# A change to a kernel

A Trainium2 kernel in raw Bass. Each change is traced through the code before it is run; then its result is given, and at the end why.

## The inputs

From the reference program:

~~~python
kernel_name = 'mk_decoder_preln_d4_seqx_r8_a0a6e4'
~~~

The reference program's inputs, by name, type and shape:

~~~text
x: float32 [16, 128, 128]
ctx_1024: float32 [16, 128, 128]
fside_SxS2_0: float32 [128, 128]
L0_attn_W_attn: float32 [128, 384]
L0_attn_W_proj: float32 [128, 128]
L0_xattn_ifgate_w: float32 [16, 384]
L0_xattn_ifgate_b: float32 [16]
L0_xattn_outnorm_w: float32 [128]
L0_ffn_w_gate: float32 [128, 8]
L0_ffn_w_noise: float32 [128, 8]
L0_ffn_Wd: float32 [8, 128, 64]
L0_ffn_bd: float32 [8, 64]
L0_ffn_Wu: float32 [8, 64, 128]
L0_ffn_bu: float32 [8, 128]
L1_attn_rotation_params: float32 [16, 8]
L1_attn_entangle_params: float32 [16, 8]
L1_xattn_ln_g: float32 [128]
L1_xattn_ln_b: float32 [128]
L1_xattn_cln_g: float32 [128]
L1_xattn_cln_b: float32 [128]
L1_xattn_Wq: float32 [128, 1024]
L1_xattn_Wkv: float32 [128, 128]
L1_xattn_Wo: float32 [1024, 128]
L1_xattn_Wff1: float32 [128, 1024]
L1_xattn_Wff2: float32 [512, 128]
L1_ffn_W1: float32 [512, 128]
L1_ffn_b1: float32 [512]
L1_ffn_W2: float32 [128, 512]
L1_ffn_b2: float32 [128]
L1_ffn_scale: float32 []
L2_attn_W_in: float32 [128, 512]
L2_attn_conv_w: float32 [256, 1, 4]
L2_attn_conv_b: float32 [256]
L2_attn_W_x: float32 [256, 96]
L2_attn_W_dt: float32 [64, 256]
L2_attn_b_dt: float32 [256]
L2_attn_A_log: float32 [256, 16]
L2_attn_D_param: float32 [256]
L2_attn_W_out: float32 [256, 128]
L2_xattn_W_q: float32 [128, 1024]
L2_xattn_W_k: float32 [128, 1024]
L2_xattn_W_v: float32 [128, 1024]
L2_xattn_W_out: float32 [1024, 128]
L2_xattn_b_out: float32 [128]
L2_ffn_w_gate: float32 [352, 128]
L2_ffn_w_up: float32 [352, 128]
L2_ffn_w_down: float32 [128, 352]
L3_attn_Wq: float32 [128, 512]
L3_attn_bq: float32 [512]
L3_attn_Wk: float32 [128, 512]
L3_attn_bk: float32 [512]
L3_attn_Wv: float32 [128, 512]
L3_attn_bv: float32 [512]
L3_attn_Wo: float32 [512, 128]
L3_attn_bo: float32 [128]
L3_attn_alpha: float32 [8, 64]
L3_attn_aug_param: float32 [1, 8, 64]
L3_attn_ln_scale: float32 [128]
L3_attn_ln_bias: float32 [128]
L3_xattn_w: float32 [1, 1, 128]
L3_xattn_u: float32 [1, 1, 128]
L3_ffn_gate_w: float32 [14, 128]
L3_ffn_w1: float32 [14, 128, 256]
L3_ffn_b1: float32 [14, 256]
L3_ffn_w2: float32 [14, 256, 128]
L3_ffn_b2: float32 [14, 128]
~~~

## The kernel

This version passes the check below. Parts that the changes do not touch are left out, as marked.

~~~python
from contextlib import ExitStack
import numpy as np
import concourse.bass as bass
from concourse import mybir
from concourse.alu_op_type import AluOpType as ALU
F32 = mybir.dt.float32
BF16 = mybir.dt.bfloat16
I32 = mybir.dt.int32
ACT = mybir.ActivationFunctionType
AX = mybir.AxisListType
P = 128
NB = 16
D = 128
QUAD = 4
NQ = NB // QUAD
TOK = NB * P
QT = QUAD * P
# ... lines 18 to 28 stand in the diff
    "l2_mamba": dict(w_in=(128, 512), conv_w=(128, 8), conv_b=(128, 2), w_x=(128, 192), w_dt=(64, 256),
                     b_dt=(128, 2), a_log=(128, 32), d_skip=(128, 2), w_out=(128, 256)),
    "l2_xattn": dict(wq=(128, 1024), wk=(128, 1024), wv=(128, 1024), wo=(128, 1024), b_out=(1, 128), bias=(128, 128)),
    "l2_ffn": dict(wg=(128, 384), wu=(128, 384), wd=(128, 352)),
    "l3_attn": dict(wq=(128, 512), wk=(128, 512), wv=(128, 512), bq=(128, 4), bk=(128, 4), bv=(128, 4),
                    wo=(128, 512), bo=(1, 128), alpha=(128, 4), aug=(128, 4), ln_scale=(128, 128),
# ... lines 35 to 39 left out
def spans(group):
    at, out = 0, {}
    for name, (rows, cols) in LAYOUT[group].items():
# ... lines 43 to 47 left out
def after(eng, sem, value):
    if whole(value) and value <= 0:
        return
    eng.wait_ge(sem, value)
def heads4(ap):
    return ap.rearrange("p (h k) -> p h k", h=4)
def along(ap, shape):
    return ap.unsqueeze(len(ap.shape)).broadcast_to(shape)
def bodies(eng, body):
    body(0, 0)
    with eng.Fori(0, NB // 2 - 1) as i:
        body(i, 1)
        body(i, 2)
    body(0, NB - 1)
    body(0, NB)
class Scope:
    def __init__(self, nc, G, tag):
        self.nc, self.G, self.tag, self.stack, self.sems = nc, G, tag, ExitStack(), []
# ... lines 66 to 71 left out
    def sb(self, name, shape, dt=F32):
        return self.stack.enter_context(self.nc.sbuf_tensor(f"{self.tag}_{name}", shape, dt))
    def sem(self, name):
        handle = self.nc.alloc_semaphore(f"{self.tag}_{name}")
        self.sems.append(handle)
        return handle
# ... lines 78 to 88 left out
    def __init__(self, eng, sem, base=0):
        self.eng, self.sem, self.base, self.n = eng, sem, base, 0
# ... lines 91 to 105 left out
    stats, own, ready = s.sem("stats"), s.sem("stats_own"), s.sem("var_ready")
# ... lines 107 to 120 left out
def layernorm(nc, G, tag, weights, src=None, rows=True, outT=None, eps=1e-5, gT=None, bT=None, also=None, fetch=None):
    src = src or (lambda b: G.x[:, b, :])
    outT = G.xnT if outT is None else outT
    spent, G.spent = G.spent, []
    for handle in G.cleared:
        nc.release_semaphore(handle)
    G.cleared = []
    with Scope(nc, G, f"ln_{tag}") as s:
        mean, ve, var_ready, rs, stats_of = row_stats(nc, s, src, eps)
        xq = s.sb("xq", [P, 2, QUAD, D])
        rstd, normed, turned, stored, copied = (
            s.sem(n) for n in ("rstd", "normed", "turned", "stored", "copied"))
# ... lines 133 to 143 left out
        def _(dve):
            stats_of(dve)
            dve.wait_ge(rstd, 1)
            with dve.Fori(0, NQ // 2) as i:
                for k in range(2):
                    q = 2 * i + k
                    dve.wait_ge(turned, 2 * i)
                    if rows:
                        dve.wait_ge(copied, 2 * i)
                    for j in range(QUAD):
# ... lines 154 to 158 left out
                        nc.vector.tensor_scalar(dst, view, mean[:, bass.ds(b, 1)], rs[:, bass.ds(b, 1)],
                                                ALU.subtract, ALU.mult).then_inc(normed, 1)
# ... lines 161 to 164 left out
        def _(pool):
# ... lines 166 to 169 left out
            with pool.Fori(0, NQ // 2) as i:
                for k in range(2):
                    q = 2 * i + k
                    pool.wait_ge(normed, QUAD * (q + 1))
                    nc.gpsimd.tensor_copy(G.xn[:, bass.ds(q * QUAD, QUAD), :], xq[:, k, :, :]).then_inc(copied, 1)
        @block.tensor
        def _(pe):
            with pe.Fori(0, NQ // 2) as i:
                for k in range(2):
                    q = 2 * i + k
                    pe.wait_ge(normed, QUAD * (q + 1))
                    pe.wait_ge(stored, 2 * i)
                    for j in range(QUAD):
                        mm = nc.tensor.transpose(G.ps[:, k, j * P:(j + 1) * P], xq[:, k, j, :], G.c["ident"])
                    mm.then_inc(turned, 1)
        @block.scalar
        def _(act):
            with act.Fori(0, NQ // 2) as i:
                for k in range(2):
                    q = 2 * i + k
                    act.wait_ge(turned, q + 1)
                    dst = outT[:, bass.ds(q * QUAD, QUAD), :]
                    bank = heads4(G.ps[:, k, :])
                    if gT is None:
                        nc.scalar.copy(dst, bank).then_inc(stored, 1)
# ... lines 195 to 210 stand in the diff
    with Scope(nc, G, cfg.tag) as s:
        q_sb = s.sb("q", [P, 2, cfg.q_cols])
# ... lines 213 to 220 stand in the diff
        recip = s.sb("recip", [P, 16])
        if wide:
            o_sb = G.xn[:, 0:8, :].rearrange("p c k -> p (c k)")
            oT = G.xn[:, 8:16, :]
# ... lines 225 to 238 stand in the diff
            for hg in range(HG):
                t = b * HG + hg
                live = lambda u: not whole(u) or 0 <= u < n_steps
                yield hg, t, live
        block = s.block()
        @block.tensor
# ... lines 245 to 271 stand in the diff
                if hg == 0:
                    after(pe, normed, b)
                for g in range(4):
                    h = 4 * hg + g
                    if cfg.v_cols == 0:
                        v = G.xn[:, b, h * dv:(h + 1) * dv]
                    elif cfg.v_cols == 64:
                        v = v_sb[:, slot, :]
                    else:
                        v = v_sb[:, slot, h * dv:(h + 1) * dv]
                    mm = nc.tensor.matmul(O[:, h * dv:(h + 1) * dv], probsT[:, hg % 2, g * P:(g + 1) * P], v,
# ... lines 283 to 291 stand in the diff
                    for c in range(4):
                        mm = nc.tensor.matmul(bank[:, c * P:(c + 1) * P], w[:, (c0 + c) * P:(c0 + c + 1) * P],
                                              tokens[:, b, :], start=True, stop=True)
                elif name == "kv":
                    nc.tensor.matmul(bank[:, 0:P], cfg.w["k"], cfg.kvT[:, b, :], start=True, stop=True)
                    pe.wait_ge(src_ready, b + 1)
                    mm = nc.tensor.matmul(bank[:, P:P + dv], src[:, slot, :], cfg.w["v"], start=True, stop=True)
                else:
                    c0, n_cols = (0, P) if name == "v" else (512 * int(name[1]), 512)
                    pe.wait_ge(src_ready, b + 1)
# ... lines 302 to 318 stand in the diff
                                              start=c == 0, stop=c == chunks - 1 and cfg.b_out is None)
# ... lines 320 to 385 stand in the diff
            def body(i, k):
                b, slot = 2 * i + k, k % 2
                for hg, t, live in steps(i, k):
# ... lines 389 to 402 stand in the diff
                        dve.wait_ge(own, b)
                        if n_end:
                            after(dve, e_made, n_end * (b - 1))
                        for half in range(2 if wide else 1):
                            hs = 8 if wide else 16
                            sl = slice(half * 512, half * 512 + hs * dv)
                            ins = nc.vector.tensor_tensor(
                                o_sb[:, sl].rearrange("p (h d) -> p h d", d=dv),
                                O[:, sl].rearrange("p (h d) -> p h d", d=dv),
                                along(recip[:, half * 8:half * 8 + hs], [P, hs, dv]), ALU.mult)
                        ins.then_inc(normed, 1)
                        if not n_end:
# ... lines 415 to 422 stand in the diff
        @block.scalar
        def _(act):
# ... lines 425 to 497 stand in the diff
        cnT = s.sb("cnT", [P, NB, P])
        context = G.ctx1[:].rearrange("p b (h d) -> p b h d", h=8)
        layernorm(nc, G, "l1_xattn", "l1_xattn")
        layernorm(nc, G, "l1_xattn_x", None, src=lambda b: G.xn[:, b, :], rows=False, gT=w["ln_g"], bT=w["ln_b"])
# ... lines 502 to 511 stand in the diff
    with Scope(nc, G, "swiglu") as s:
        gate = s.sb("gate", [P, 2, QT])
        hidden = s.sb("hidden", [P, CH, QT])
        made, gated, multiplied, out_made, added = (s.sem(n) for n in ("made", "gated", "multiplied", "out_made", "added"))
        block = s.block()
        @block.tensor
        def _(pe):
            with pe.Fori(0, NQ) as q:
                tokens = G.xnT[:, bass.ds(q * QUAD, QUAD), :]
# ... lines 521 to 530 left out
                pe.wait_ge(added, q)
# ... lines 532 to 547 left out
        def _(dve):
            with dve.Fori(0, NQ) as q:
# ... lines 550 to 556 left out
                nc.vector.tensor_tensor(x, x, heads4(G.ps[:, 4, :]), ALU.add).then_inc(added, 1)
def l1_ffn(nc, G):
# ... lines 559 to 561 left out
    with Scope(nc, G, "l1_ffn") as s:
# ... lines 563 to 569 left out
        zeroed, shifted, staged, low1, low2, w1_set, w2_set, h_made, gelued, out_made, added = (
            s.sem(n) for n in ("zeroed", "shifted", "staged", "low1", "low2", "w1_set", "w2_set", "h_made", "gelued",
# ... lines 572 to 623 left out
        def _(dve):
            def body(i, k):
# ... lines 626 to 630 left out
                    nc.vector.scalar_tensor_tensor(w1[:, slot, :], G.ps[:, 0, :], w["scale"], w["w1"], ALU.mult,
                                                   ALU.add).then_inc(w1_set, 1)
                    dve.wait_ge(low2, b + 1)
                    after(dve, out_made, b - 1)
                    nc.vector.scalar_tensor_tensor(w2[:, slot, :], G.ps[:, 1, :], w["scale"], w["w2"], ALU.mult,
                                                   ALU.add).then_inc(w2_set, 1)
                if before:
                    dve.wait_ge(out_made, b)
                    nc.vector.tensor_tensor(G.x[:, b - 1, :], G.x[:, b - 1, :], G.ps[:, 4, 0:P], ALU.add)                      .then_inc(added, 1)
            bodies(dve, body)
        @block.scalar
        def _(act):
            def body(i, k):
# ... lines 644 to 648 left out
                for c in range(4):
                    ins = nc.scalar.activation(hT[:, slot, c * P:(c + 1) * P], G.ps[:, 2 + slot, c * P:(c + 1) * P],
                                               ACT.Gelu, bias=w["b1"][:, c:c + 1])
                ins.then_inc(gelued, 1)
            bodies(act, body)
def l2_xattn(nc, G):
    w = G.w["l2_xattn"]
    with Scope(nc, G, "l2_xattn_in") as s:
        bias = s.sb("bias", [P, 16, P])
        own = s.sem("own")
        def prepare(dve):
            for h in range(16):
# ... lines 661 to 672 stand in the diff
        link.note(nc.vector.max(top8[:, b, :], logits[:, b, :]))
    link.catch()
    second = along(top8[:, :, 1], [P, NB, n])
    same, rank, more, keep = (work[:, j, :, :] for j in range(4))
# ... lines 677 to 691 left out
def l0_moe(nc, G):
    w = G.w["l0_moe"]
    E, CH = 8, 4
    layernorm(nc, G, "l0_moe", "l0_moe", rows=False)
    with Scope(nc, G, "l0_moe") as s:
# ... lines 697 to 706 left out
        (scored, own, shifted, exped, gates_set, turned, gatesT_set, staged, made, relued, multiplied, out_made,
         added) = (s.sem(n) for n in ("scored", "own", "shifted", "exped", "gates_set", "turned", "gatesT_set",
# ... lines 709 to 711 left out
        def _(pe):
            for b in range(NB):
                mm = nc.tensor.matmul(G.ps[:, 0, b * E:(b + 1) * E], G.xnT[:, b, :], w["wg"], start=True, stop=True)
            mm.then_inc(scored, 1)
            pe.wait_ge(gates_set, 1)
            for b in range(NB):
                mm = nc.tensor.transpose(G.ps[0:E, 4 + b // 4, (b % 4) * P:(b % 4 + 1) * P], gates[:, b, :], G.c["ident"])
            mm.then_inc(turned, 1)
# ... lines 720 to 730 left out
                        nc.tensor.matmul(G.ps[:, 2 * (c % 2) + 1, :], G.c["sel_e"][:, c * P:(c + 1) * P],
                                         gatesT[:, bass.ds(q * QUAD, QUAD), :], start=True, stop=True).then_inc(made, 1)
# ... lines 733 to 791 left out
def l0_mlstm(nc, G):
    w = G.w["l0_mlstm"]
    H, DH, CAP = 8, 16, 15.0
    W = DH + 1
    layernorm(nc, G, "l0_mlstm", "l0_mlstm", rows=False)
    with Scope(nc, G, "l0_mlstm") as s:
        k_sb = s.sb("k", [64, 2, 512])
        q_sb = s.sb("q", [64, 2, 512])
# ... lines 800 to 808 left out
        decay = s.sb("decay", [P, 2, 512])
# ... lines 810 to 843 left out
                mm = nc.tensor.transpose(G.ps[:, 2, b * H:(b + 1) * H], a_row[:, b * P:(b + 1) * P], G.c["ident"][0:H, 0:H])
# ... lines 845 to 852 left out
            def project(b):
                pe.wait_ge(q_set, b) if not whole(b) or b else None
                for j in range(4):
                    mm = nc.tensor.matmul(G.ps[0:64, 6, j * P:(j + 1) * P], G.c["sel16"][:, j * 64:(j + 1) * 64],
                                          G.xnT[:, b, :], start=True, stop=True)
                mm.then_inc(q_made, 1)
            def times_v(b, step, slot):
                t = 2 * b + step
                pe.wait_ge(multiplied, t + 1)
                if step == 0:
                    after(pe, o_read, b - 1)
                for g in range(4):
                    h = 4 * step + g
                    mm = nc.tensor.matmul(G.ps[:, 4 + slot, h * W:(h + 1) * W], weights[:, step, g * P:(g + 1) * P],
                                          G.ctx1[:, b, h * W:(h + 1) * W], start=True, stop=True)
                mm.then_inc(summed, 1)
# ... lines 869 to 948 left out
            link(nc.vector.tensor_tensor_scan(cs[:], G.c["keep"], gate_f[:], 0.0, ALU.mult, ALU.add))
            link(nc.vector.scalar_tensor_tensor(a_row[:], gate_i[:], CAP, cs[:], ALU.mult, ALU.add))
            flat = neg_m[:].rearrange("h b t -> h (b t)")
            link(nc.vector.tensor_tensor_scan(flat, G.c["drop"], a_row[:], 0.0, ALU.add, ALU.max))
# ... lines 953 to 995 left out
def l2_mamba(nc, G):
    w = G.w["l2_mamba"]
    R, NS, PAD = 64, 16, 3
    layernorm(nc, G, "l2_mamba", "l2_mamba", rows=False, fetch="l3_moe")
    with Scope(nc, G, "l2_mamba") as s:
        A = s.sb("A", [P, 2, NS])
# ... lines 1002 to 1049 left out
                        mm = nc.tensor.matmul(G.ps[:, bank, :], G.c["ident"][R:R + 32, row:row + 1].broadcast_to([32, P]),
                                              xd[R:R + 32, :], start=True, stop=True)
# ... lines 1052 to 1058 left out
                        nc.tensor.matmul(G.ps[:, 4 + half, :], G.c["ident"], hc[:, half, :], start=n == 0,
                                         stop=n == NS - 1).then_inc(y_summed, 1)
# ... lines 1061 to 1179 left out
    scale, inverse = (m[:, 0:n] for m in small)
    blocks = lambda a: a.rearrange("p (n k) -> p n k", k=FP4)
    link(v.tensor_reduce(scale, src, AX.X, ALU.max, apply_absolute_value=True))
# ... lines 1183 to 1197 left out
    I = 352
# ... lines 1199 to 1262 left out
                    mm = nc.tensor.transpose(G.ps[:, 0, j * P:(j + 1) * P], xq[:, j, :], G.c["ident"])
# ... lines 1264 to 1273 left out
                def turn(j):
                    pe.wait_ge(h_copied, QUAD * q + max(j - 1, 0))
                    for c, (lo, rows) in enumerate(CH):
                        mm = nc.tensor.transpose(G.ps[0:rows, (5, 7)[j % 2], c * P:(c + 1) * P], hid[:, j, lo:lo + rows],
                                                 G.c["ident"])
                    mm.then_inc(h_turned, 1)
# ... lines 1280 to 1312 left out
def l3_attn(nc, G):
    w = G.w["l3_attn"]
    H, DH, CH = 8, 64, 4
    layernorm(nc, G, "l3_attn", "l3_attn", rows=False)
    with Scope(nc, G, "l3_attn") as s:
        decay = s.sb("decay", [P, CH])
        rest = s.sb("rest", [P, CH])
        rest_bv = s.sb("rest_bv", [P, CH])
        keep = s.sb("keep", [P, CH, QUAD, P])
        q_sb = s.sb("q", [P, CH, QT])
        qk = s.sb("qk", [P, CH, QT])
        s_row = s.sb("s_row", [H, QT])
        top = s.sb("top", [P, QUAD])
        probs = s.sb("probs", [P, QUAD, H])
        probsT = s.sb("probsT", [H, QT])
        v_sb = s.sb("v", [P, 2, QT])
# ... lines 1329 to 1344 left out
                    nc.tensor.matmul(G.ps[:, c % 2, :], w["wq"][:, c * P:(c + 1) * P], tokens, start=True, stop=True)
                    nc.tensor.matmul(G.ps[:, 2 + c % 2, :], w["wk"][:, c * P:(c + 1) * P], tokens, start=True, stop=True)\
# ... lines 1347 to 1350 left out
                    mm = nc.tensor.matmul(G.ps[0:H, 4, :], w["heads"][:, c * H:(c + 1) * H], qk[:, c, :], start=c == 0,
                                          stop=c == CH - 1)
# ... lines 1353 to 1360 left out
                    mm = nc.tensor.transpose(G.ps[0:H, 5, j * P:(j + 1) * P], probs[:, j, :], G.c["ident"])
# ... lines 1362 to 1365 left out
                    nc.tensor.matmul(G.ps[:, 6, :], w["wv"][:, c * P:(c + 1) * P], tokens, start=True, stop=True)
                    nc.tensor.matmul(G.ps[:, 7, :], G.c["sel_e"][:, c * P:(c + 1) * P], probsT[:], start=True, stop=True)\
# ... lines 1368 to 1443 left out
        rstd, own = s.sem("rstd"), s.sem("own")
# ... lines 1445 to 1461 left out
def l3_rwkv(nc, G):
    w = G.w["l3_rwkv"]
    W = P + 2
# ... lines 1465 to 1467 left out
        keep = s.sb("keep", [P, QUAD, W])
# ... lines 1469 to 1477 left out
        (own, zeroed, ew_set, keep_set, r_set, cur_set, kv_set, scanned, wkv_set, turned, added) = (s.sem(n) for n in (
            "own", "zeroed", "ew_set", "keep_set", "r_set", "cur_set", "kv_set", "scanned", "wkv_set", "turned", "added"))
# ... lines 1480 to 1543 left out
                    mm = nc.tensor.transpose(G.ps[:, slot, j * P:(j + 1) * P], wkv[:, slot, j, :], G.c["ident"])
                mm.then_inc(turned, 1)
            pairs(pe, body)
def l3_moe(nc, G):
    w = G.w["l3_moe"]
    E, CH = 14, 2
# ... lines 1550 to 1552 left out
        probs = s.sb("probs", [P, NB, E])
# ... lines 1554 to 1571 left out
                mm = nc.tensor.transpose(G.ps[0:E, 4 + b // 4, (b % 4) * P:(b % 4 + 1) * P], gates[:, b, :], G.c["ident"])
# ... lines 1573 to 1672 left out
        nc.vector.tensor_copy(G.ident_bf[:], G.c["ident"])
        nc.vector.tensor_copy(G.mask_qk_bf[:], G.c["mask_qk"])
        nc.vector.tensor_copy(G.mask_kq_bf[:], G.c["mask_kq"])
def store(nc, G, out):
    with Scope(nc, G, "store") as s:
        stored = s.sem("stored")
# ... lines 1679 to 1685 left out
    def __init__(self):
        self.pack, self.w, self.loaded, self.spent, self.cleared = {}, {}, {}, [], []
# ... lines 1688 to 1690 left out
        G = State()
        def sb(name, shape, dt=F32):
            return stack.enter_context(nc.sbuf_tensor(name, shape, dt))
        G.x = sb("x", [P, NB, D])
        G.xn = sb("xn", [P, NB, D])
        G.xnT = sb("xnT", [P, NB, P])
        G.ctxT = sb("ctxT", [P, NB, P])
        G.ctx1 = sb("ctx1", [P, NB, 8 * 17])
        G.aps = aps
        G.neg_half = sb("neg_half", [P, P])
        G.ones = sb("ones", [P, 512])
        G.ident_bf = sb("ident_bf", [P, P], BF16)
        G.mask_qk_bf = sb("mask_qk_bf", [P, P], BF16)
        G.mask_kq_bf = sb("mask_kq_bf", [P, P], BF16)
# ... lines 1705 to 1727 left out
def constants():
    t = np.arange(P)
    n_values = 256 - 16 + 1
    values = 1.0 - np.power(np.linspace(0.0, 1.0, n_values, dtype=np.float32), np.float32(1.0 / np.e))
    values = np.concatenate([np.ones(15, np.float32), values.astype(np.float32)])
# ... lines 1733 to 1771 stand in the diff
                         wq=heads_of_64(a["L1_xattn_Wq"]), wkk=np.tile(wkv[:, :64], (1, 2)), wv=wkv[:, 64:],
                         wo=by_rows(a["L1_xattn_Wo"]), wff1=a["L1_xattn_Wff1"], wff2=by_rows(a["L1_xattn_Wff2"]))
    L["l1_ffn"] = dict(w1=a["L1_ffn_W1"].T, b1=by_feature(a["L1_ffn_b1"]), w2=by_rows(a["L1_ffn_W2"].T),
# ... lines 1775 to 1779 left out
    L["l2_xattn"] = dict(wq=heads_of_64(a["L2_xattn_W_q"]), wk=heads_of_64(a["L2_xattn_W_k"]), wv=a["L2_xattn_W_v"],
                         wo=by_rows(a["L2_xattn_W_out"]), b_out=a["L2_xattn_b_out"][None, :], bias=a["fside_SxS2_0"])
    rows352 = lambda m: by_rows(np.concatenate([m, np.zeros((384 - 352, D), m.dtype)]))
    L["l2_ffn"] = dict(wg=rows352(a["L2_ffn_w_gate"]), wu=rows352(a["L2_ffn_w_up"]), wd=a["L2_ffn_w_down"])
    heads = np.zeros((P, 4, 8))
# ... lines 1785 to 1787 left out
    L["l3_attn"] = dict(wq=a["L3_attn_Wq"], wk=a["L3_attn_Wk"], wv=a["L3_attn_Wv"], bq=b("bq"), bk=b("bk"), bv=b("bv"),
                        wo=by_rows(a["L3_attn_Wo"]), bo=a["L3_attn_bo"][None, :], alpha=b("alpha"), aug=b("aug_param"),
# ... lines 1790 to 1824 left out
~~~

## The check

Each version is built for the chip and then run in the instruction-level simulator with its race detector on. The run must end, and the outputs must be finite and agree with the reference within bounds. A version can fail by a data race, a semaphore race, a deadlock, NaN or inf, wrong values, a read of memory that it has not written, or a refusal by the build. The simulator fills memory that was never written with NaN and refuses most reads of bytes that still belong to an earlier tile.

## Change 1, to the kernel above

~~~diff
--- before.py
+++ after.py
@@ -18,11 +18,11 @@
 NEG = -1.0e30
 LAYOUT = {
     "const": dict(ident=(128, 128), mask_qk=(128, 128), mask_kq=(128, 128), decay=(128, 128),
-                  sel8=(128, 512), sel16=(128, 256), keep=(8, TOK), drop=(8, TOK), sel_e=(8, 512), pairs=(128, 8)),
-    "l0_attn": dict(wq=(128, 512), wk=(128, 512), wv=(128, 128), wo=(128, 128)),
+                  heads=(128, 16), sel16=(128, 256), keep=(8, TOK), drop=(8, TOK), sel_e=(8, 512), pairs=(128, 8)),
+    "l0_attn": dict(wq=(128, 128), wk=(128, 128), wv=(128, 128), wo=(128, 128)),
     "l0_mlstm": dict(wi=(128, 24), wf=(128, 24), bi=(8, 1), bf=(8, 1), gain=(128, 128)),
     "l0_moe": dict(wg=(128, 8), wd=(128, 512), bd=(128, 4), wu=(128, 512), bu=(8, 128)),
-    "l1_attn": dict(rot=(128, 4), ent=(128, 4)),
+    "l1_attn": dict(rot=(128, 1), ent=(128, 1)),
     "l1_xattn": dict(ln_g=(128, 1), ln_b=(128, 1), cln_g=(128, 1), cln_b=(128, 1), wq=(128, 1024), wkk=(128, 128),
                      wv=(128, 64), wo=(128, 1024), wff1=(128, 1024), wff2=(128, 512)),
     "l1_ffn": dict(w1=(128, 512), b1=(128, 4), w2=(128, 512), b2=(1, 128), scale=(128, 1)),
@@ -195,16 +195,17 @@
                     else:
                         nc.scalar.activation(dst, bank, ACT.Identity, bias=bT, scale=gT).then_inc(stored, 1)
 class Heads:
-    def __init__(self, tag, dqk, dv, decay, q_cols, k_cols, v_cols, kvT, proj, end, reader, w, scale, q_scale, b_out,
-                 add, add_eye):
-        self.tag, self.dqk, self.dv, self.decay = tag, dqk, dv, decay
+    def __init__(self, tag, dv, narrow, v_cols, kvT, proj, end, reader, w, q_cols=P, k_cols=P, scale=None, q_scale=None,
+                 b_out=None, mask=None, bias=None, on_keys=None):
+        self.tag, self.dv, self.narrow = tag, dv, narrow
         self.q_cols, self.k_cols, self.v_cols, self.kvT = q_cols, k_cols, v_cols, kvT
         self.proj, self.end, self.reader, self.w = proj, end, reader, w
-        self.scale, self.q_scale, self.b_out, self.add, self.add_eye = scale, q_scale, b_out, add, add_eye
+        self.scale, self.q_scale, self.b_out = scale, q_scale, b_out
+        self.mask, self.bias, self.on_keys = mask, bias, on_keys
 def attention(nc, G, cfg):
     HG = 4
-    dv = cfg.dv
-    lag_t, lag_v = (2, 3) if cfg.decay else (1, 2)
+    LAG_T, LAG_V = 2, 3
+    dv, narrow = cfg.dv, cfg.narrow
     n_proj, n_end = len(cfg.proj), len(cfg.end)
     full = len(cfg.proj) > 3
     wide = dv == 64
@@ -213,8 +214,9 @@
         k_sb = s.sb("k", [P, 2, cfg.k_cols])
         v_sb = s.sb("v", [P, 2, cfg.v_cols]) if cfg.v_cols else None
         src = s.sb("src", [P, 2, P])
+        k_one = s.sb("k_one", [P, 2, 512]) if narrow else None
+        biased = s.sb("biased", [P, 2, 512]) if cfg.bias else None
         probs = s.sb("probs", [P, 2, 512])
-        decayed = s.sb("decayed", [P, 2, 512]) if cfg.decay else probs
         probsT = s.sb("probsT", [P, 2, 512])
         neg_max = s.sb("neg_max", [P, 2, 4])
         row_sum = s.sb("row_sum", [P, 2, 16])
@@ -225,14 +227,19 @@
         else:
             o_sb = s.sb("o", [P, 16 * dv])[:]
             oT = s.sb("oT", [P, 1, P])[:]
-        sem_names = ("src_ready", "scored", "maxed", "exped", "decay_done", "turned", "copied", "summed",
+        sem_names = ("src_ready", "k_copied", "k_ready", "scored", "bias_added", "maxed", "exped", "turned", "copied", "summed",
                      "p_made", "p_free", "e_made", "e_free", "normed", "own", "added")
-        (src_ready, scored, maxed, exped, decay_done, turned, copied, summed, p_made, p_free, e_made, e_free, normed,
-         own, added) = (s.sem(n) for n in sem_names)
-        S = [G.ps[:, 0, :], G.ps[:, 1, :]]
-        T = [G.ps[:, 2, :], G.ps[:, 3, :]]
+        (src_ready, k_copied, k_ready, scored, bias_added, maxed, exped, turned, copied, summed, p_made, p_free, e_made,
+         e_free, normed, own, added) = (s.sem(n) for n in sem_names)
+        bank = lambda *ns: [G.ps[:, n, :] for n in ns]
+        if narrow:
+            S, T, PB, EB = bank(0, 1), bank(2, 3), bank(5, 6), bank(7)
+        elif cfg.bias:
+            S, T, PB, EB = bank(0), bank(2), bank(3, 6), bank(1, 7)
+        else:
+            S, T, PB, EB = bank(0, 1), bank(2), bank(3, 6), bank(7)
         O = G.ps[:, 4:6, :].rearrange("p b n -> p (b n)")
-        PB, EB = G.ps[:, 6, :], G.ps[:, 7, :]
+        of = lambda banks, t: banks[t % len(banks)]
         def steps(i, k):
             b = 2 * i + k
             n_steps = NB * HG
@@ -245,27 +252,28 @@
         def _(pe):
             def head(h):
                 step, j = h // 4, h % 4
-                if cfg.dqk == 8:
-                    return slice(32 * step, 32 * step + 32), j, j
                 half, c = step % 2, 4 * (step // 2) + j
                 return slice(64 * half, 64 * half + 64), c, c if full else 0
             def scores(t, hg, slot):
-                after(pe, exped, t - 1)
-                bank = S[hg % 2]
-                if cfg.add is not None:
-                    nc.tensor.matmul(bank, cfg.add_eye, cfg.add(hg), start=True, stop=False, skip_group_check=True)
-                for g in range(4):
-                    rows, qc, kc = head(4 * hg + g)
-                    mm = nc.tensor.matmul(bank[:, g * P:(g + 1) * P], q_sb[rows, slot, qc * P:(qc + 1) * P],
-                                          k_sb[rows, slot, kc * P:(kc + 1) * P], start=cfg.add is None,
-                                          stop=True, skip_group_check=cfg.add is not None)
+                after(pe, bias_added if cfg.bias else exped, t + 1 - len(S))
+                bank = of(S, hg)
+                if cfg.mask is not None:
+                    nc.tensor.matmul(bank, G.ident_bf[:], cfg.mask, start=True, stop=False)
+                if narrow:
+                    pe.wait_ge(k_ready, t + 1)
+                    mm = nc.tensor.matmul(bank, q_sb[:, slot, :], k_one[:, hg % 2, :], start=cfg.mask is None, stop=True)
+                else:
+                    for g in range(4):
+                        rows, qc, kc = head(4 * hg + g)
+                        mm = nc.tensor.matmul(bank[:, g * P:(g + 1) * P], q_sb[rows, slot, qc * P:(qc + 1) * P],
+                                              k_sb[rows, slot, kc * P:(kc + 1) * P], start=True, stop=True)
                 mm.then_inc(scored, 1)
             def turn(u, hg):
-                after(pe, decay_done if cfg.decay else exped, u + 1)
-                after(pe, copied, u - 1)
+                after(pe, exped, u + 1)
+                after(pe, copied, u + 1 - len(T))
                 for g in range(4):
-                    mm = nc.tensor.transpose(T[hg % 2][:, g * P:(g + 1) * P],
-                                             decayed[:, hg % 2, g * P:(g + 1) * P], G.c["ident"])
+                    mm = nc.tensor.transpose(of(T, hg)[:, g * P:(g + 1) * P],
+                                             probs[:, hg % 2, g * P:(g + 1) * P], G.c["ident"])
                 mm.then_inc(turned, 1)
             def times_v(u, hg, b, slot):
                 after(pe, copied, u + 1)
@@ -283,9 +291,13 @@
                                           start=True, stop=True)
                 mm.then_inc(summed, 1)
             def project(n, b, slot):
-                name, bank = cfg.proj[n][0], PB
-                after(pe, p_free, (n_proj * b + n))
-                if name in ("q0", "q1", "k0", "k1"):
+                name, bank = cfg.proj[n][0], of(PB, n_proj * slot + n)
+                after(pe, p_free, n_proj * b + n + 1 - len(PB))
+                if name == "qk":
+                    tokens = cfg.kvT[:, b, :]
+                    nc.tensor.matmul(bank[:, 0:P], cfg.w["q"], tokens, start=True, stop=True)
+                    mm = nc.tensor.matmul(bank[:, P:2 * P], cfg.w["k"], tokens, start=True, stop=True)
+                elif name in ("q0", "q1", "k0", "k1"):
                     w = cfg.w[name[0]]
                     tokens = G.xnT if name[0] == "q" else cfg.kvT
                     c0 = 4 * int(name[1])
@@ -302,17 +314,18 @@
                     mm = nc.tensor.matmul(bank[:, 0:n_cols], src[:, slot, :], cfg.w["v"][:, c0:c0 + n_cols],
                                           start=True, stop=True)
                 mm.then_inc(p_made, 1)
-            def finish(n, b):
-                name, bank = cfg.end[n][0], EB
+            def finish(n, b, slot):
+                name, bank = cfg.end[n][0], of(EB, n_end * slot + n)
                 if n == 0:
                     pe.wait_ge(normed, b + 1)
-                after(pe, e_free, n_end * b + n)
+                after(pe, e_free, n_end * b + n + 1 - len(EB))
                 if name[0] == "t":
                     c0 = 4 * int(name[1])
                     for c in range(min(4, 16 * dv // P)):
                         mm = nc.tensor.transpose(bank[:, c * P:(c + 1) * P], o_sb[:, (c0 + c) * P:(c0 + c + 1) * P],
                                                  G.c["ident"])
                 else:
+                    pe.wait_ge(e_free, n_end * b + n)
                     chunks = 16 * dv // P
                     for c in range(chunks):
                         mm = nc.tensor.matmul(bank[:, 0:P], oT[:, c, :], cfg.w["o"][:, c * P:(c + 1) * P],
@@ -320,66 +333,72 @@
                     if cfg.b_out is not None:
                         mm = nc.tensor.matmul(bank[:, 0:P], G.c["ones_row"], cfg.b_out, start=False, stop=True)
                 mm.then_inc(e_made, 1)
+            def pieces(i, k, hg, t, live, place):
+                b, slot = 2 * i + k, k % 2
+                for n, (_, *at) in enumerate(cfg.proj):
+                    if live(t + HG) and at == [hg, place]:
+                        project(n, b + 1, 1 - slot)
+                for n, (_, *at) in enumerate(cfg.end):
+                    if live(t - HG) and at == [hg, place]:
+                        finish(n, b - 1, 1 - slot)
             def body(i, k):
                 b, slot = 2 * i + k, k % 2
                 for hg, t, live in steps(i, k):
                     if live(t):
-                        if hg == 0:
+                        if hg == 0 and n_proj:
                             pe.wait_ge(p_free, n_proj * (b + 1))
-                            if cfg.q_scale is not None:
-                                pe.wait_ge(src_ready, b + 1)
+                        if hg == 0 and cfg.q_scale is not None:
+                            pe.wait_ge(src_ready, b + 1)
                         scores(t, hg, slot)
-                    if live(t - lag_t):
-                        turn(t - lag_t, (hg - lag_t) % HG)
-                    if live(t - lag_v):
-                        u_hg = (hg - lag_v) % HG
-                        u_b, u_slot = (b, slot) if hg >= lag_v else (b - 1, 1 - slot)
-                        times_v(t - lag_v, u_hg, u_b, u_slot)
-                    if live(t + HG):
-                        for n, (_, at) in enumerate(cfg.proj):
-                            if at == hg:
-                                project(n, b + 1, 1 - slot)
-                    if live(t - HG):
-                        for n, (_, at) in enumerate(cfg.end):
-                            if at == hg:
-                                finish(n, b - 1)
+                    pieces(i, k, hg, t, live, 0)
+                    if live(t - LAG_T):
+                        turn(t - LAG_T, (hg - LAG_T) % HG)
+                    pieces(i, k, hg, t, live, 1)
+                    if live(t - LAG_V):
+                        u_hg = (hg - LAG_V) % HG
+                        u_b, u_slot = (b, slot) if hg >= LAG_V else (b - 1, 1 - slot)
+                        times_v(t - LAG_V, u_hg, u_b, u_slot)
+                    pieces(i, k, hg, t, live, 2)
             for n in range(n_proj):
                 project(n, 0, 0)
             bodies(pe, body)
-        def empties(eng, me, i, k, hg, live, t):
+        def empties(eng, me, i, k, hg, live, t, *places):
             b, slot = 2 * i + k, k % 2
             if live(t + HG):
-                for n, (name, at) in enumerate(cfg.proj):
-                    if at == hg and me in cfg.reader[name]:
+                for n, (name, *at) in enumerate(cfg.proj):
+                    if at[0] == hg and at[1] in places and me in cfg.reader[name]:
                         take_projected(eng, me, n, b + 1, 1 - slot)
             if live(t - HG):
-                for n, (name, at) in enumerate(cfg.end):
-                    if at == hg and me in cfg.reader[name]:
-                        take_end(eng, me, n, b - 1)
-        def take_end(eng, me, n, b):
-            name = cfg.end[n][0]
+                for n, (name, *at) in enumerate(cfg.end):
+                    if at[0] == hg and at[1] in places and me in cfg.reader[name]:
+                        take_end(eng, me, n, b - 1, 1 - slot)
+        def take_end(eng, me, n, b, slot):
+            name, bank = cfg.end[n][0], of(EB, n_end * slot + n)
             eng.wait_ge(e_made, n_end * b + n + 1)
             if name == "p":
-                nc.vector.tensor_tensor(G.x[:, b, :], G.x[:, b, :], EB[:, 0:P], ALU.add).then_inc(e_free, 1)
+                nc.vector.tensor_tensor(G.x[:, b, :], G.x[:, b, :], bank[:, 0:P], ALU.add).then_inc(e_free, 1)
             else:
                 c0, n_c = 4 * int(name[1]), min(4, 16 * dv // P)
                 copy = nc.scalar.copy if me == "A" else nc.vector.tensor_copy
-                copy(oT[:, c0:c0 + n_c, :].rearrange("p c k -> p (c k)"), EB[:, 0:n_c * P]).then_inc(e_free, 1)
+                copy(oT[:, c0:c0 + n_c, :].rearrange("p c k -> p (c k)"), bank[:, 0:n_c * P]).then_inc(e_free, 1)
         def take_projected(eng, me, n, b, slot):
-            name = cfg.proj[n][0]
+            name, bank = cfg.proj[n][0], of(PB, n_proj * slot + n)
             copy = nc.scalar.copy if me == "A" else nc.vector.tensor_copy
             eng.wait_ge(p_made, n_proj * b + n + 1)
             if name == "kv":
-                copy(k_sb[:, slot, :], PB[:, 0:P])
-                ins = copy(v_sb[:, slot, :], PB[:, P:P + dv])
+                copy(k_sb[:, slot, :], bank[:, 0:P])
+                ins = copy(v_sb[:, slot, :], bank[:, P:P + dv])
+            elif name == "qk":
+                nc.scalar.activation(q_sb[:, slot, :], bank[:, 0:P], ACT.Copy, scale=cfg.scale)
+                ins = copy(k_sb[:, slot, :], bank[:, P:2 * P])
             elif name == "v":
-                ins = copy(v_sb[:, slot, :], PB[:, 0:P])
+                ins = copy(v_sb[:, slot, :], bank[:, 0:P])
             else:
                 c0 = 512 * int(name[1])
                 if name[0] == "q" and me == "A":
-                    ins = nc.scalar.activation(q_sb[:, slot, c0:c0 + 512], PB, ACT.Copy, scale=cfg.scale)
+                    ins = nc.scalar.activation(q_sb[:, slot, c0:c0 + 512], bank, ACT.Copy, scale=cfg.scale)
                 else:
-                    ins = copy((v_sb if name[0] == "v" else k_sb)[:, slot, c0:c0 + 512], PB)
+                    ins = copy((v_sb if name[0] == "v" else k_sb)[:, slot, c0:c0 + 512], bank)
             ins.then_inc(p_free, 1)
         @block.vector
         def _(dve):
@@ -389,14 +408,25 @@
                     if live(t):
                         dve.wait_ge(scored, t + 1)
                         after(dve, exped, t - 1)
-                        nc.vector.tensor_reduce(neg_max[:, hg % 2, :], heads4(S[hg % 2]), AX.X, ALU.max,
+                        values = of(S, hg)
+                        if cfg.bias:
+                            values = biased[:, hg % 2, :]
+                            nc.vector.tensor_tensor(values, of(S, hg), cfg.bias(hg), ALU.add).then_inc(bias_added, 1)
+                            dve.wait_ge(bias_added, t + 1)
+                        nc.vector.tensor_reduce(neg_max[:, hg % 2, :], heads4(values), AX.X, ALU.max,
                                                 negate=True).then_inc(maxed, 1)
-                    if live(t - lag_t):
-                        u, par = t - lag_t, (hg - lag_t) % 2
+                    empties(dve, "V", i, k, hg, live, t, 0)
+                    if live(t - LAG_T):
+                        u, par = t - LAG_T, (hg - LAG_T) % 2
                         dve.wait_ge(turned, u + 1)
                         after(dve, summed, u - 1)
-                        nc.vector.tensor_copy(probsT[:, par, :], T[par]).then_inc(copied, 1)
-                    if hg == lag_v - 1 and live(t - HG):
+                        if cfg.on_keys is not None:
+                            nc.vector.tensor_tensor(heads4(probsT[:, par, :]), heads4(of(T, par)),
+                                                    cfg.on_keys.unsqueeze(1).broadcast_to([P, 4, P]), ALU.mult)\
+                              .then_inc(copied, 1)
+                        else:
+                            nc.vector.tensor_copy(probsT[:, par, :], of(T, par)).then_inc(copied, 1)
+                    if hg == LAG_V - 1 and live(t - HG):
                         dve.wait_ge(summed, HG * b)
                         dve.wait_ge(exped, HG * b)
                         nc.vector.reciprocal(recip[:], row_sum[:, 1 - slot, :]).then_inc(own, 1)
@@ -415,8 +445,8 @@
                             dve.wait_ge(normed, b)
                             nc.vector.tensor_tensor(G.x[:, b - 1, :], G.x[:, b - 1, :], o_sb, ALU.add)\
                               .then_inc(added, 1)
-                    empties(dve, "V", i, k, hg, live, t)
-            for n, (name, _) in enumerate(cfg.proj):
+                    empties(dve, "V", i, k, hg, live, t, 1, 2)
+            for n, (name, _, _) in enumerate(cfg.proj):
                 if "V" in cfg.reader[name]:
                     take_projected(dve, "V", n, 0, 0)
             bodies(dve, body)
@@ -425,73 +455,71 @@
             def body(i, k):
                 b, slot = 2 * i + k, k % 2
                 for hg, t, live in steps(i, k):
+                    empties(act, "A", i, k, hg, live, t, 0)
                     if live(t):
                         act.wait_ge(maxed, t + 1)
-                        after(act, decay_done if cfg.decay else turned, t - 1)
+                        after(act, turned, t - 1)
                         if hg == 0:
                             after(act, normed, b - 1)
+                        values = biased[:, hg % 2, :] if cfg.bias else of(S, hg)
                         for g in range(4):
                             h = 4 * hg + g
                             ins = nc.scalar.activation(probs[:, hg % 2, g * P:(g + 1) * P],
-                                                       S[hg % 2][:, g * P:(g + 1) * P], ACT.Exp,
+                                                       values[:, g * P:(g + 1) * P], ACT.Exp,
                                                        bias=neg_max[:, hg % 2, g:g + 1],
                                                        accum_out=row_sum[:, slot, h:h + 1])
                         ins.then_inc(exped, 1)
-                    empties(act, "A", i, k, hg, live, t)
-            for n, (name, _) in enumerate(cfg.proj):
+                    empties(act, "A", i, k, hg, live, t, 1, 2)
+            for n, (name, _, _) in enumerate(cfg.proj):
                 if "A" in cfg.reader[name]:
                     take_projected(act, "A", n, 0, 0)
             bodies(act, body)
         @block.gpsimd
         def _(pool):
-            stage = cfg.v_cols > 0
-            def scale_q(b, slot):
-                pool.wait_ge(p_free, b + 1)
-                nc.gpsimd.tensor_tensor(heads4(q_sb[:, slot, :]), heads4(k_sb[:, slot, :]),
-                                        along(cfg.q_scale[:], [P, 4, P]), ALU.mult).then_inc(src_ready, 1)
-            def stage_src(b, slot):
-                nc.gpsimd.tensor_copy(src[:, slot, :], cfg.kvT[:, b, :]).then_inc(src_ready, 1)
+            def stage(b, slot):
+                if cfg.q_scale is None:
+                    nc.gpsimd.tensor_copy(src[:, slot, :], cfg.kvT[:, b, :]).then_inc(src_ready, 1)
+                else:
+                    nc.gpsimd.tensor_copy(k_sb[:, slot, :], cfg.kvT[:, b, :]).then_inc(k_copied, 1)
+                    pool.wait_ge(k_copied, b + 1)
+                    nc.gpsimd.tensor_tensor(q_sb[:, slot, :], k_sb[:, slot, :], cfg.q_scale.broadcast_to([P, P]), ALU.mult)\
+                      .then_inc(src_ready, 1)
             def body(i, k):
                 b, slot = 2 * i + k, k % 2
                 for hg, t, live in steps(i, k):
-                    if hg == 0 and stage and live(t + HG):
-                        after(pool, p_made, n_proj * b)
-                        stage_src(b + 1, 1 - slot)
-                    if hg == 0 and cfg.q_scale is not None and live(t + HG):
-                        scale_q(b + 1, 1 - slot)
-                    if cfg.decay and live(t):
-                        pool.wait_ge(exped, t + 1)
-                        after(pool, turned, t - 1)
-                        nc.gpsimd.tensor_tensor(heads4(decayed[:, hg % 2, :]), heads4(probs[:, hg % 2, :]),
-                                                G.c["decay"].unsqueeze(1).broadcast_to([P, 4, P]),
-                                                ALU.mult).then_inc(decay_done, 1)
-            if stage:
-                stage_src(0, 0)
-                bodies(pool, body)
-            elif cfg.q_scale is not None:
-                scale_q(0, 0)
-                bodies(pool, body)
+                    if narrow and live(t):
+                        if hg == 0 and n_proj:
+                            pool.wait_ge(p_free, n_proj * (b + 1))
+                        after(pool, scored, t - 1)
+                        nc.gpsimd.tensor_tensor(heads4(k_one[:, hg % 2, :]),
+                                                k_sb[:, slot, :].unsqueeze(1).broadcast_to([P, 4, P]),
+                                                along(G.c["heads"][:, 4 * hg:4 * hg + 4], [P, 4, P]), ALU.mult)\
+                          .then_inc(k_ready, 1)
+                    if hg == 0 and live(t + HG):
+                        if cfg.q_scale is not None:
+                            after(pool, scored, HG * b)
+                        else:
+                            after(pool, p_made, n_proj * b)
+                        stage(b + 1, 1 - slot)
+            stage(0, 0)
+            bodies(pool, body)
 def l0_attn(nc, G):
     layernorm(nc, G, "l0_attn", "l0_attn")
     w = G.w["l0_attn"]
     attention(nc, G, Heads(
-        tag="l0_attn", dqk=8, dv=8, decay=True, q_cols=512, k_cols=512, v_cols=P, kvT=G.xnT,
-        proj=[("q0", 0), ("k0", 1), ("v", 2)], end=[("t0", 3), ("p", 3)],
-        reader=dict(q0="A", k0="V", v="V", t0="A", p="V"), w=dict(q=w["wq"], k=w["wk"], v=w["wv"], o=w["wo"]),
-        scale=8 ** -0.5, q_scale=None, b_out=None, add_eye=G.ident_bf[:],
-        add=lambda hg: G.mask_qk_bf[:].unsqueeze(1).broadcast_to([P, 4, P])))
+        tag="l0_attn", dv=8, narrow=True, v_cols=P, kvT=G.xnT, proj=[("qk", 0, 2), ("v", 2, 2)], end=[("t0", 3, 0), ("p", 3, 2)],
+        reader=dict(qk="A", v="A", t0="A", p="V"), w=dict(q=w["wq"], k=w["wk"], v=w["wv"], o=w["wo"]), scale=8 ** -0.5,
+        mask=G.mask_qk_bf[:].unsqueeze(1).broadcast_to([P, 4, P]), on_keys=G.c["decay"]))
 def l1_attn(nc, G):
     w = G.w["l1_attn"]
     with Scope(nc, G, "l1_attn_in") as s:
-        q_scale = s.sb("q_scale", [P, 4])
+        q_scale = s.sb("q_scale", [P, 1])
         own = s.sem("own")
         def prepare(dve):
             nc.vector.scalar_tensor_tensor(q_scale[:], w["rot"], 8 ** -0.5, w["ent"], ALU.mult, ALU.mult).then_inc(own, 1)
         layernorm(nc, G, "l1_attn", "l1_attn", also=prepare)
-        attention(nc, G, Heads(
-            tag="l1_attn", dqk=8, dv=8, decay=False, q_cols=512, k_cols=512, v_cols=0, kvT=G.xnT,
-            proj=[("q0", 1)], end=[], reader=dict(q0="V"), w=dict(q=G.c["sel8"]), scale=None, q_scale=q_scale,
-            b_out=None, add=None, add_eye=None))
+        attention(nc, G, Heads(tag="l1_attn", dv=8, narrow=True, v_cols=0, kvT=G.xnT, proj=[], end=[], reader={}, w={},
+                               q_scale=q_scale[:]))
 def l1_xattn(nc, G):
     w = G.w["l1_xattn"]
     with Scope(nc, G, "l1_xattn_in") as s:
@@ -502,10 +530,10 @@
         layernorm(nc, G, "l1_xattn_c", None, src=lambda b: context[:, b, :, 0:16], rows=False, outT=cnT,
                   gT=w["cln_g"], bT=w["cln_b"])
         attention(nc, G, Heads(
-            tag="l1_xattn", dqk=64, dv=64, decay=False, q_cols=1024, k_cols=P, v_cols=64, kvT=cnT,
-            proj=[("q0", 0), ("q1", 1), ("kv", 1)], end=[("t0", 2), ("t1", 2), ("p", 3)],
-            reader=dict(q0="A", q1="A", kv="V", t0="A", t1="V", p="V"), w=dict(q=w["wq"], k=w["wkk"], v=w["wv"], o=w["wo"]),
-            scale=64 ** -0.5, q_scale=None, b_out=None, add=None, add_eye=None))
+            tag="l1_xattn", dv=64, narrow=False, q_cols=1024, v_cols=64, kvT=cnT,
+            proj=[("q0", 0, 0), ("q1", 0, 2), ("kv", 2, 2)], end=[("t0", 3, 0), ("t1", 3, 1), ("p", 3, 2)],
+            reader=dict(q0="A", q1="A", kv="V", t0="A", t1="V", p="V"),
+            w=dict(q=w["wq"], k=w["wkk"], v=w["wv"], o=w["wo"]), scale=64 ** -0.5))
     swiglu(nc, G, w)
 def swiglu(nc, G, w):
     CH = 4
@@ -661,12 +689,12 @@
                 nc.vector.tensor_scalar(bias[:, h, :], w["bias"], 2.0 ** -(h + 1), None, ALU.mult).then_inc(own, 1)
         layernorm(nc, G, "l2_xattn", "l2_xattn", also=prepare, rows=False)
         attention(nc, G, Heads(
-            tag="l2_xattn", dqk=64, dv=64, decay=False, q_cols=1024, k_cols=1024, v_cols=1024, kvT=G.ctxT,
-            proj=[("q0", 0), ("q1", 0), ("k0", 1), ("k1", 1), ("v0", 2), ("v1", 2)],
-            end=[("t0", 2), ("t1", 3), ("p", 3)],
+            tag="l2_xattn", dv=64, narrow=False, q_cols=1024, k_cols=1024, v_cols=1024, kvT=G.ctxT,
+            proj=[("q0", 0, 0), ("q1", 0, 2), ("k0", 1, 0), ("k1", 1, 2), ("v0", 2, 0), ("v1", 2, 2)],
+            end=[("t0", 3, 0), ("t1", 3, 1), ("p", 3, 2)],
             reader=dict(q0="A", q1="A", k0="V", k1="V", v0="A", v1="A", t0="A", t1="A", p="V"),
-            w=dict(q=w["wq"], k=w["wk"], v=w["wv"], o=w["wo"]), scale=64 ** -0.5, q_scale=None, b_out=w["b_out"],
-            add_eye=G.c["ident"], add=lambda hg: bias[:, 4 * hg:4 * hg + 4, :].rearrange("p h k -> p (h k)")))
+            w=dict(q=w["wq"], k=w["wk"], v=w["wv"], o=w["wo"]), scale=64 ** -0.5, b_out=w["b_out"],
+            bias=lambda hg: bias[:, 4 * hg:4 * hg + 4, :].rearrange("p h k -> p (h k)")))
 def top_two(nc, dve, own, G, logits, top8, work, gates, n):
     link = Link(dve, own)
     for b in range(NB):
@@ -1733,39 +1761,34 @@
     back = t[:, None] - t[None, :]
     decay = np.where(back >= 0, values[np.clip(back, 0, P - 1)], 0.0)
     later = np.where(back >= 0, 0.0, NEG)
-    sel8, sel16 = np.zeros((D, 4, 4, 32)), np.zeros((D, 4, 2, 32))
+    heads = np.repeat(np.eye(16), 8, axis=0)
+    sel16 = np.zeros((D, 4, 2, 32))
     for d in range(D):
-        sel8[d, d // 8 % 4, d // 32, d % 8] = 1.0
         sel16[d, d // 16 % 4, d // 64, d % 16] = 1.0
     sel_e = np.repeat(np.eye(8), 64, axis=1)
     pairs = np.zeros((P, 8))
     pairs[2 + 2 * np.arange(8), np.arange(8)] = 1.0
     inside = np.broadcast_to((np.arange(TOK) % P != 0)[None, :], (8, TOK))
-    return dict(ident=np.eye(P), mask_qk=later, mask_kq=later.T, decay=decay, sel8=sel8.reshape(D, 512),
+    return dict(ident=np.eye(P), mask_qk=later, mask_kq=later.T, decay=decay.T, heads=heads,
                 sel16=sel16.reshape(D, 256), sel_e=sel_e, pairs=pairs, keep=inside * 1.0, drop=np.where(inside, 0.0, NEG))
 def by_rows(w, rows=P):
     n = w.shape[0] // rows
     return w.reshape(n, rows, -1).transpose(1, 0, 2).reshape(rows, -1)
 def by_feature(v, rows=P):
     return v.reshape(-1, rows).T
-def heads_of_8(w):
-    padded = np.zeros((w.shape[0], 4, 4, 32), w.dtype)
-    padded[..., :8] = w.reshape(-1, 4, 4, 8).transpose(0, 2, 1, 3)
-    return padded.reshape(-1, 512)
 def heads_of_64(w):
     return w.reshape(-1, 2, 2, 4, 64).transpose(0, 1, 3, 2, 4).reshape(-1, 1024)
 def laid_out(a):
     wa = a["L0_attn_W_attn"]
     L = {"const": constants()}
-    L["l0_attn"] = dict(wq=heads_of_8(wa[:, :128]), wk=heads_of_8(wa[:, 128:256]), wv=wa[:, 256:], wo=a["L0_attn_W_proj"])
+    L["l0_attn"] = dict(wq=wa[:, :128], wk=wa[:, 128:256], wv=wa[:, 256:], wo=a["L0_attn_W_proj"])
     gates = a["L0_xattn_ifgate_w"]
     L["l0_mlstm"] = dict(wi=by_rows(gates[:8].T), wf=by_rows(gates[8:].T), bi=a["L0_xattn_ifgate_b"][:8, None],
                          bf=a["L0_xattn_ifgate_b"][8:, None],
                          gain=np.broadcast_to(a["L0_xattn_outnorm_w"], (P, D)))
     L["l0_moe"] = dict(wg=a["L0_ffn_w_gate"], wd=a["L0_ffn_Wd"].transpose(1, 0, 2).reshape(D, 512),
                        bd=by_feature(a["L0_ffn_bd"]), wu=by_rows(a["L0_ffn_Wu"].reshape(512, D)), bu=a["L0_ffn_bu"])
-    eight = lambda v: heads_of_8(v.reshape(1, D)).reshape(4, P).T
-    L["l1_attn"] = dict(rot=eight(a["L1_attn_rotation_params"]), ent=eight(a["L1_attn_entangle_params"]))
+    L["l1_attn"] = dict(rot=a["L1_attn_rotation_params"].reshape(D, 1), ent=a["L1_attn_entangle_params"].reshape(D, 1))
     wkv = a["L1_xattn_Wkv"]
     L["l1_xattn"] = dict(ln_g=by_feature(a["L1_xattn_ln_g"]), ln_b=by_feature(a["L1_xattn_ln_b"]),
                          cln_g=by_feature(a["L1_xattn_cln_g"]), cln_b=by_feature(a["L1_xattn_cln_b"]),
~~~

### Trace

1. The hunks in order.
- LAYOUT: `sel8` becomes `heads=(128, 16)`; `l0_attn` wq/wk become 128 columns; `rot`, `ent` become (128, 1).
- `Heads`/`attention` head: `narrow`, `mask`, `bias`, `on_keys`; lags fixed at 2 and 3; new buffers `k_one`, `biased`; `decayed` gone.
- Semaphores: `k_copied`, `k_ready`, `bias_added` added, `decay_done` removed. Bank lists S, T, PB, EB per mode.
- PE: `scores`, `turn`, `project`, `finish`, `pieces` with places 0, 1, 2.
- Vector, scalar: bias add, `on_keys` multiply, `empties` split by place. Pool: `stage`, `k_one`.
- Callers, constants and weight packing follow.

2. Bank disjointness. `O = G.ps[:, 4:6, :]` covers banks 4 and 5. In narrow mode PB is banks 5 and 6. With dv=8, O columns are 0 to 127, so only bank 4 is used. Wide plain (l1_xattn): S 0,1; T 2; PB 3,6; EB 7; O 4,5. Wide bias (l2_xattn): S 0; T 2; PB 3,6; EB 1,7; O 4,5. Every mode is disjoint.

3. Bank parity. `of(PB, n_proj * slot + n)` uses the slot for b's parity. For l0 n_proj=2, so the bank is n%2; l1_xattn n_proj=3, global index 3b+n has parity 3*slot+n; l2 n_proj=6. Parities match, so `p_free >= n_proj*b+n+1-2` frees the item two earlier, which used the same bank. That count needs in-order frees: in l0 both readers are A. In l1_xattn q0 A, q1 A, kv V; in l2 the k items are V. Could `p_free` reach a count through a different item? Each item waits on `p_free` up to two before it.

4. l1_xattn: item m waits for p_free >= m-1, with items 0..m-1 made. Suppose m=3 (q0 of b=1), waiting p_free >= 2. Items 0,1 (A) and 2 (kv, V) are outstanding; A is in order, V independent. Can V free kv before A frees q1? kv is made after the wait p_free >= 2+1-2=1, so q0 is freed; q1 (item 1, bank 6) and kv (item 2, bank 3) are both outstanding. V may free item 2 first, giving p_free = 2 with q1 unread. Item 3 writes bank `PB[3%2]` = 6, which is q1's bank, still being read by ScalarE.
Does anything else order it? At b=0 the prologue projects items 0,1,2; then body(0,0) begins `pe.wait_ge(p_free, n_proj * (b + 1))` = 3 before scores, and item 3 comes in `pieces(...,0)` after it. That closes across blocks. Within a block, item 5 (kv, 2) waits p_free >= 4: items 0..2 are done, items 3 and 4 are both A, in order, so count 4 means item 3. Item 4 waits >= 3: met by the block wait. Closed.

5. As a semaphore race: increments of `p_free` come from A and V. Wait at 2 (item 2's wait is 1, prologue): before item 2 is made only A increments. At the wait n_proj*(b+1), all increments are needed. In l1_xattn, item 5's wait of 4 can be met by item 3 only. No ambiguity.

6. l2_xattn: items q0 A, q1 A, k0 V, k1 V, v0 A, v1 A, at base 6b. k0 (n=2) waits base+1: q0 freed, only A live. k1 (n=3) waits base+2, items q0, q1 (A) and k0 (V) made. Item k0 occupies bank of index 2, even; q1 is odd. V can free k0 before A frees q1: count base+2 from q0+k0, while q1 in bank 6 is unread. k1 writes bank `of(PB, 3)` = bank 6. What else orders it? Prologue: `for n in range(n_proj): project(n, 0, 0)` has nothing between. PE: q0→bank 3, q1→bank 6, k0 (wait p_free≥1)→bank 3, k1 (wait p_free≥2)→bank 6.
In the prologue, Scalar takes q0, q1 and Vector takes k0 after `p_made` ≥ 3. After q0 is freed, PE runs k0's four matmuls while Scalar copies q1 (512 columns, begun at once if q1 is made). Vector then copies k0. Nothing orders Vector's k0 copy after Scalar's q1 copy. So wait value 2 can be reached by either of two engines' increments: a wait different increments can meet.

7. Does a timing margin matter? PE never observes q1's free otherwise; Vector's k0 path waits only on `p_made`. The same pattern recurs at v0 (n=4, wait base+3): made q0,q1,k0,k1; k0 and k1 V in order, q1 A; the bank is k0's. In the steady loop q1 at (0,2), k0 at (1,0): between them PE runs `scores(t+1)`, which waits `bias_added` t+1 with len(S)=1, i.e. on Vector's add for step t; that says nothing of Scalar. `turn` at hg=0 precedes q1. In steady state k1 at (1,2) follows `turn(t-2)` and `times_v(t-3)`: `after(pe, exped, u + 1)` waits for exp of step t-2, hg=3 of the preceding block. At step hg=1, u=t-2; Scalar's q1 take at hg=0 comes after that exp, so it is not covered either. Is a transitive path through Vector present? Vector at hg=1 does `after(dve, exped, t - 1)`, satisfied by step t-2, Scalar still before q1. Open.

8. Old code waited `after(pe, p_free, n_proj*b+n)`, all earlier items, so counts were unambiguous. The new wait with one less loses that with mixed readers. For EB in l2: t0 A, t1 A, p V, with `pe.wait_ge(e_free, n_end * b + n)` before p. Item t0 of the next block waits 3b+0+1-2 = already implied; then t1 waits 3b: t0 (A) and previous p (V) outstanding. Previous p is item 3b-1, t0 item 3b; count 3b could be reached by t0's free with p's unread. Vector's p read at hg=3 precedes many Vector steps that PE waits for through `copied` and `normed`, so that closes. In l1_xattn EB has one bank, so each wait is total.

9. Other places. `k_one` (pool): waits `p_free`, or same-queue `k_sb` in l1_attn; there k_sb is written by Pool and read by Pool on the same partitions, with `pool.wait_ge(k_copied, b + 1)` ordering the write. `after(pool, scored, t - 1)` protects `k_one[hg%2]`. The mask product: `G.ident_bf` times a bf16 mask opens an fp32 accumulation in one bank, onto which the `k_one` product adds with `start=False`, one group. `heads` as repeat(eye(16), 8) masks head h rows 8h..8h+7, so the contraction over 128 rows gives head h. `decay.T` on transposed probs is [key, query], consistent. `cfg.bias(hg)` is SBUF with one PSUM input, legal. Bank S[0] in l2 is freed by `bias_added`, and `biased` slots by `exped` t-1.

10. Weighing: the riskiest place is `after(pe, p_free, n_proj * b + n + 1 - len(PB))` in l2_xattn, where k1's wait of 2 can be met by q0 plus q1 or by q0 plus k0, from Scalar and Vector unordered. The detector would flag the semaphore at the wait, before or along with the bank 6 conflict. Both engines increment one semaphore, so a semaphore race is the likeliest first report; the bank data race is the alternative. The other modes trace clean, so the forecast is a failure at l2_xattn's projections.

Verdict before the run: it fails with a semaphore race (chance of passing: 24 in 100).

### Result

The version failed with a semaphore race.

~~~text
SemaphoreRace: DVE (I-8862) increments semaphore 193:l2_xattn_p_free from 2 to 3 and is not ordered after PE (I-8325)'s wait for it >= 2, which can be met by Activation (I-9121) (incremented it to 2) and also by this update: on hardware the wait may pass after either.
~~~

## Trying a fix

Step 6 found it. The message's wait for `l2_xattn_p_free` >= 2 is k1's in `project`: Activation's increment to 2 is q1's, and DVE's from 2 to 3 is k0's. Here q1 and k0, the two items before k1, have different readers, and on the one `p_free` a wait that counts both is unambiguous. v1 has the same slip after k1 and v0.

~~~diff
--- before.py
+++ after.py
@@ -293,5 +293,6 @@
             def project(n, b, slot):
                 name, bank = cfg.proj[n][0], of(PB, n_proj * slot + n)
-                after(pe, p_free, n_proj * b + n + 1 - len(PB))
+                mixed = n >= 2 and cfg.reader[cfg.proj[n - 2][0]] != cfg.reader[cfg.proj[n - 1][0]]
+                after(pe, p_free, n_proj * b + n + 1 - (1 if mixed else len(PB)))
                 if name == "qk":
                     tokens = cfg.kvT[:, b, :]
~~~

k1 now waits for base+3 and v1 for base+5, so no increment is left to choose between. Elsewhere two same-engine frees keep their order, or the block wait has already counted everything before q0. The k0 and v0 copies come at place 0 of their steps, before either longer wait at place 2, so no cycle appears. The e_free counts close through `normed`. A second fault hidden in l2_xattn or later remains the main risk. Chance of passing: 85 in 100.

The patched version stopped with an error in the simulator.

~~~text
ValueError: sem-ge-reg wait on semaphore #195 (l2_xattn_e_free) compares with register PE_tmp_8523 = -1, which the hardware reads as unsigned 4294967295. A wait value must be between 0 and 2147483647.
~~~

### A second try, on top of the first

The first fault no longer shows; another does. The message's value is -1, in a wait for `l2_xattn_e_free` by PE. `bodies` runs `body(i, 1)` with a register i. At i = 0 this makes b = 1, and `finish(0, b - 1, ...)` computes 3*0 + 0 + 1 - 2 = -1, since l2_xattn has two EB banks. `after` drops such a value only when it is whole, and here it is a register expression. Change 1's `e_free` line set this off. A repair must keep the value at or above 0 without reusing a bank early. Item 0 can wait for 3b, everything before it: Vector frees the preceding p before it increments `normed` for this block, which PE has just waited for. The `p_free` twin is safe, because its register b is at least 2.

~~~diff
--- before.py
+++ after.py
@@ -320,5 +320,5 @@
                 if n == 0:
                     pe.wait_ge(normed, b + 1)
-                after(pe, e_free, n_end * b + n + 1 - len(EB))
+                after(pe, e_free, n_end * b + n + 1 - (len(EB) if n else 1))
                 if name[0] == "t":
                     c0 = 4 * int(name[1])
~~~

The three waits in l2_xattn become 3b, 3b and 3b+1 (p then waits for 3b+2 as well), so none is negative and t0 starts with every earlier end item freed. The wait for 3b adds no cycle, since the p it counts precedes `normed` on Vector. With one EB bank nothing changes. The remaining register waits in `attention` come out at 0 or more for b = 1. Risk stays with l2_xattn's later steps and values, which no run has yet reached. Chance of passing: 85 in 100.

The patched version passed the check.

The run confirms that both faults are gone and that no later one shows; the patched version was not run on a chip. The `p_free` hunk cures the race with more order than the banks need: k1 and v1 also wait for k0 and v0 in the other bank, so that overlap is given up. The `e_free` hunk adds only order that `normed` already gave. The `p_free` hunk did not pass alone; the `e_free` hunk was not run alone.

## Why change 1 failed

The deciding rule is the first message's: a wait races when an increment that it did not count can also meet it and is ordered neither after the wait nor after the increments that it counted. `take_projected` increments the one `p_free` from Scalar or Vector, and the earlier kernel was protected by waiting for `n_proj * b + n`, every item issued before. The second rule is the second message's: a wait value held in a register is read as unsigned, so it must not go below 0. The earlier `n_end * b + n` could not.

A chip could be harmed: if k0 is freed before q1, PE may write bank 6 while ScalarE still reads q1 there, which the Trainium skill's PSUM page calls a collision with wrong data. Not run.

The trace in hindsight. Step 6 decided it: with q0 freed, q1 and k0 are outstanding, and k1's wait can be reached through either engine. Step 8 names what protected the old kernel, the full count.

Steps 4 and 5 hold on a recount: l1_xattn's item 3 waits for 2 but follows the block's wait for 3, and its item 5 waits for 4.

The result settles step 10's open order: the semaphore race was reported first. The bank 6 conflict that step 6 also names is in no message; in the patched version k1 waits for q1 and k0 both.

Step 8 rightly takes t0's `e_free` count as implied, but it does not put b = 0 into 3b+0+1-2. That value, in a register, stopped the first try. The patched version passed with t0 waiting for 3b, so its pass does not test step 8's closing with the shorter count.

To carry over. When a wait on a semaphore that two engines increment is loosened from the count of everything issued to a smaller count, list which increments can make up that count. If an unordered engine can supply one, the wait does not show which buffer was freed. Put the smallest loop value into the smaller count too: a register wait must not go below 0.
